# A change to a kernel

A Trainium2 kernel in Tile. Each change is traced through the code before it is run; then its result is given, and at the end why.

## The inputs

From the reference program:

~~~python
kernel_name = 'mk_decoder_preln_d1_seqx_r4_e43b97'
~~~

The reference program's inputs, by name, type and shape:

~~~text
x: float32 [16, 112, 512]
ctx_2048: float32 [16, 375, 512]
mask_BxS2_ik0: int32 [16, 375]
L0_attn_Wq: float32 [512, 512]
L0_attn_Wk: float32 [512, 512]
L0_attn_Wv: float32 [512, 512]
L0_attn_Wo: float32 [512, 512]
L0_attn_Wdown: float32 [32, 32]
L0_attn_Wup: float32 [32, 32]
L0_xattn_Wq: float32 [512, 512]
L0_xattn_bq: float32 [512]
L0_xattn_Wk: float32 [512, 512]
L0_xattn_bk: float32 [512]
L0_xattn_Wv: float32 [512, 512]
L0_xattn_bv: float32 [512]
L0_xattn_Wo: float32 [512, 512]
L0_xattn_bo: float32 [512]
L0_xattn_ln_gamma: float32 [512]
L0_xattn_ln_beta: float32 [512]
L0_xattn_residual_scale: float32 []
L0_ffn_W1: float32 [2048, 512]
L0_ffn_W2: float32 [512, 2048]
L0_ffn_W3: float32 [2048, 512]
~~~

## The kernel

This version passes the check below. Parts that the changes do not touch are left out, as marked.

~~~python
import math
from contextlib import ExitStack
import concourse.bass as bass
import concourse.tile as tile
from concourse import mybir
from concourse.bass import ds, ts
from concourse.masks import make_identity
from concourse._compat import with_exitstack
F32 = mybir.dt.float32
I32 = mybir.dt.int32
U8 = mybir.dt.uint8
AF = mybir.ActivationFunctionType
ALU = mybir.AluOpType
AX = mybir.AxisListType
P = 128
B, S, D = 16, 112, 512
S2 = 375
NT = B * S
TT = NT // P
C = D // P
H, DH = 16, 32
HG = 4
KC = 3
KP = S2 // KC
FF = 2048
FC = FF // P
GB = 4
GT = GB * S
NG = B // GB
EPS = 1e-5
LIM = 1e4
SCALE = 1.0 / math.sqrt(DH)
CLIP = 50.0 * math.sqrt(DH)
FB = 2 * P
# ... lines 35 to 62 left out
):
    nc = tc.nc
    keep = ctx.enter_context(tc.tile_pool(name="keep", bufs=1))
    ps = ctx.enter_context(tc.tile_pool(name="ps", bufs=2, space=bass.MemoryType.PSUM))
    def psum(tag, bufs, shape):
        return ps.tile(shape, F32, tag=tag, bufs=bufs, name=tag)
    ident = keep.tile([P, P], F32, name="ident")
    make_identity(nc, ident)
    eps_t = keep.tile([P, 1], F32, name="eps_t")
    nc.gpsimd.memset(eps_t, EPS)
    ones = keep.tile([P, DH], F32, name="ones")
    nc.gpsimd.memset(ones, 1.0)
    xr = keep.tile([P, TT, D], F32, name="xr")
    xyT = keep.tile([P, C, NT], F32, name="xyT")
# ... lines 77 to 79 left out
    lnp = both.enter_context(tc.tile_pool(name="lnp", bufs=2))
    def ln_stats(src, mv, k):
        st = lnp.tile([P, 6], F32, tag="st", name="st")
        nc.vector.bn_stats(st, src)
        nc.vector.bn_aggr(mv[:, k, :], st)
    def ln_rstd(mv, n):
        rstd = lnp.tile([P, TT], F32, tag="rstd", name="rstd")
        nc.scalar.activation(rstd[:, :n], mv[:, :n, 1], AF.Sqrt, bias=eps_t)
        nc.vector.reciprocal(rstd[:, :n], rstd[:, :n])
        return rstd
    def normalise(dst, src, mv, rstd, k):
        nc.vector.tensor_scalar(
            dst, src, mv[:, k, 0:1], rstd[:, k : k + 1], op0=ALU.subtract, op1=ALU.mult
        )
    def nan_clean(dst, src, fin):
        nc.gpsimd.tensor_scalar(dst, src, LIM, -LIM, op0=ALU.min, op1=ALU.max)
        nc.vector.tensor_scalar(fin, src, 0.0, 0.0, op0=ALU.mult, op1=ALU.is_equal)
        nc.vector.scalar_tensor_tensor(
            dst, in0=src, scalar=0.0, in1=dst, op0=ALU.max, op1=ALU.min
        )
        nc.vector.copy_predicated(dst, fin, src)
    def nan_clean_bounded(dst, src):
        nc.gpsimd.tensor_scalar(dst, src, LIM, -LIM, op0=ALU.min, op1=ALU.max)
        nc.vector.scalar_tensor_tensor(
            dst, in0=src, scalar=0.0, in1=dst, op0=ALU.max, op1=ALU.min
        )
    def to_features(src, t):
        tr = psum("mm", 2, [P, C, P])
        for c in range(C):
            nc.tensor.transpose(tr[:, c, :], src[:, ts(c, P)], ident)
        nc.scalar.copy(xyT[:, :, ts(t, P)], tr)
    def project_tokens(w, t):
        acc = psum("mm", 2, [P, D])
        for c in range(C):
            nc.tensor.matmul(
                acc, xyT[:, c, ts(t, P)], w[:, c, :], start=(c == 0), stop=(c == C - 1)
            )
        return acc
    def score_pair(rows):
        t = psum("sc", 2, [P, 2, 512])
        return t, t[:rows, :, : HG * S].rearrange("p i (j s) -> p i j s", j=HG)
    def weighted_values(y, sums, v, es, first, last):
        n = v.shape[0]
        for j in range(C):
# ... lines 124 to 136 left out
    def store_features(y, sums, b, scale):
        r = lnp.tile([P, C, S], F32, tag="r", name="r", bufs=1)
        nc.vector.reciprocal(r, sums)
        nc.vector.scalar_tensor_tensor(
            xyT[:, :, ts(b, S)], in0=y, scalar=scale, in1=r, op0=ALU.mult, op1=ALU.mult
        )
    def whole_tiles(g):
        return range((g * GT) // P, ((g + 1) * GT) // P)
    xw = both.enter_context(tc.tile_pool(name="xw", bufs=1))
    w_xq = xw.tile([P, C, D], F32, name="w_xq")
    w_xk = xw.tile([P, C, D], F32, name="w_xk")
    w_xv = xw.tile([P, C, D], F32, name="w_xv")
    w_xo = xw.tile([P, C, D], F32, name="w_xo")
    with ExitStack() as scope:
        sw = scope.enter_context(tc.tile_pool(name="sw", bufs=1))
        wq = sw.tile([P, C, D], F32, name="wq")
        wk = sw.tile([P, C, D], F32, name="wk")
        wv = sw.tile([P, C, D], F32, name="wv")
        wo = sw.tile([P, C, D], F32, name="wo")
        bd_down = sw.tile([P, P], F32, name="bd_down")
        bd_up = sw.tile([P, P], F32, name="bd_up")
# ... lines 158 to 162 left out
        with tc.tile_pool(name="raw", bufs=2) as raw:
            for src, dst in ((a_wq, wq), (a_wk, wk), (a_wv, wv), (a_wo_t, wo)):
                w = raw.tile([P, C, D], F32, tag="w", name="w")
# ... lines 166 to 182 left out
        qk = scope.enter_context(tc.tile_pool(name="qk", bufs=2))
        att = scope.enter_context(tc.tile_pool(name="att", bufs=4))
        mv1 = lnp.tile([P, TT, 2], F32, tag="mv", name="mv1")
# ... lines 186 to 188 left out
        for t in range(TT):
            xn = lnp.tile([P, D], F32, tag="xn", name="xn")
            normalise(xn, xr[:, t, :], mv1, rstd1, t)
            to_features(xn, t)
        for g in range(NG):
            qT = qk.tile([P, C, GT], F32, tag="qT", name="qT")
            kT = qk.tile([P, C, GT], F32, tag="kT", name="kT")
# ... lines 196 to 208 left out
            for bl in range(GB):
# ... lines 210 to 219 left out
                v = att.tile([S, H, DH], F32, tag="v", name="v", bufs=5)
                nc.scalar.copy(v.rearrange("p h r -> p (h r)"), acc[:S, :])
                vs.append(v)
            for bl in range(GB):
# ... lines 224 to 236 left out
                for _, sc in scs:
                    mx = att.tile([S, 2, HG], F32, tag="mx", name="mx")
                    nc.vector.tensor_reduce(mx, sc, AX.X, ALU.max)
                    e = att.tile([S, 2, HG, S], F32, tag="e", name="e", bufs=3)
# ... lines 241 to 244 left out
                    for i in range(2):
# ... lines 246 to 248 left out
                        eT = att.tile([S, HG, S], F32, tag="eT", name="eT", bufs=8)
# ... lines 250 to 256 left out
            mv = lnp.tile([P, TT, 2], F32, tag="mv", name="mv2")
# ... lines 258 to 262 left out
            for k, t in enumerate(tiles):
                xn = lnp.tile([P, D], F32, tag="xn", name="xn")
                normalise(xn, xr[:, t, :], mv, rstd, k)
                hs = lnp.tile([P, D], F32, tag="hs", name="hs")
                nan_clean_bounded(hs, xn)
                to_features(hs, t)
    with ExitStack() as scope:
        xc = scope.enter_context(tc.tile_pool(name="xc", bufs=1))
        xp = scope.enter_context(tc.tile_pool(name="xp", bufs=2))
        bq = xc.tile([P, C], F32, name="bq")
        bk = xc.tile([P, C], F32, name="bk")
        nc.scalar.dma_start(out=bq, in_=c_bq)
        nc.scalar.dma_start(out=bk, in_=c_bk)
        rows = {}
        for name, src in (("bv", c_bv), ("bo", c_bo), ("gamma", c_gamma), ("beta", c_beta)):
            rows[name] = xc.tile([P, D], F32, name=name)
            nc.scalar.dma_start(out=rows[name], in_=src.partition_broadcast(P))
        rs = xc.tile([P, 1], F32, name="rs")
        nc.scalar.dma_start(out=rs, in_=c_rs.partition_broadcast(P))
        nc.vector.tensor_scalar(rs, rs, 0.0, 0.3, op0=ALU.max, op1=ALU.min)
        mi = xc.tile([KP, B * KC], I32, name="mi")
        nc.scalar.dma_start(out=mi, in_=mask_t)
        hi = xc.tile([KP, B * KC], F32, name="hi")
        nc.vector.tensor_scalar(hi, mi, 0.5, 2.0 * CLIP, op0=ALU.is_gt, op1=ALU.mult)
        nc.vector.tensor_scalar(hi, hi, -CLIP, None, op0=ALU.add)
        zero = xc.tile([KP, B * KC], F32, name="zero")
        nc.vector.tensor_scalar(zero, hi, 0.0, None, op0=ALU.min)
        def queries(g):
            qT = xp.tile([P, C, GT], F32, tag="qT", name="qT")
            for j in range(C):
                acc = psum("mm", 2, [P, D])
                for c in range(C):
                    nc.tensor.matmul(
                        acc[:, :GT],
                        w_xq[:, c, ts(j, P)],
                        xyT[:, c, ts(g, GT)],
                        start=(c == 0),
                        stop=(c == C - 1),
                    )
                raw = xp.tile([P, GT], F32, tag="qraw", name="raw")
                nc.scalar.activation(raw, acc[:, :GT], AF.Identity, bias=bq[:, j : j + 1])
                fin = xp.tile([P, GT], U8, tag="qfin", name="fin")
                nan_clean(qT[:, j, :], raw, fin)
            return qT
        def keys_values(b):
            craw = xp.tile([P, C, S2], F32, tag="craw", name="craw", bufs=1)
            nc.sync.dma_start(out=craw, in_=ctx_t[b])
            cT = xp.tile([P, C, S2], F32, tag="cT", name="cT")
            for half in range(2):
                fin = xp.tile([P, 2, S2], U8, tag="cfin", name="fin")
                nan_clean(cT[:, ts(half, 2), :], craw[:, ts(half, 2), :], fin)
            kT = xp.tile([P, C, S2], F32, tag="kT", name="kT")
            for half in range(2):
                raw = xp.tile([P, 2, S2], F32, tag="kraw", name="raw")
# ... lines 317 to 330 left out
                fin = xp.tile([P, 2, S2], U8, tag="cfin", name="fin")
                nan_clean(kT[:, ts(half, 2), :], raw, fin)
            v = xp.tile([KP, KC, H, DH], F32, tag="v", name="v")
            for kc in range(KC):
# ... lines 335 to 343 left out
                raw = xp.tile([KP, H, DH], F32, tag="vraw", name="raw")
# ... lines 345 to 347 left out
                fin = xp.tile([KP, H, DH], U8, tag="vfin", name="fin")
                nan_clean(v[:, kc, :, :], raw, fin)
            return kT, v
        def attend(b, qT, kT, v):
# ... lines 352 to 354 left out
            for kc in range(KC):
# ... lines 356 to 368 left out
                for _, sc in scs:
                    e = xp.tile([KP, 2, HG, S], F32, tag="e", name="e", bufs=5)
# ... lines 371 to 383 left out
        for g in range(NG):
# ... lines 385 to 391 left out
            mvd = lnp.tile([P, TT, 2], F32, tag="mv", name="mvd")
            deltas = []
            for k, t in enumerate(tiles):
                acc = project_tokens(w_xo, t)
                raw = lnp.tile([P, D], F32, tag="xn", name="raw")
                nc.vector.tensor_tensor(raw, acc, rows["bo"], ALU.add)
                d = xp.tile([P, D], F32, tag="d", name="d", bufs=4)
                fin = lnp.tile([P, D], U8, tag="fin", name="fin")
# ... lines 400 to 404 left out
            mv = lnp.tile([P, TT, 2], F32, tag="mv", name="mv3")
# ... lines 406 to 408 left out
                nc.gpsimd.tensor_tensor(d, d, rows["gamma"], ALU.mult)
# ... lines 410 to 413 left out
            for k, t in enumerate(tiles):
                xn = lnp.tile([P, D], F32, tag="hs", name="xn")
# ... lines 416 to 418 left out
    fw = ctx.enter_context(tc.tile_pool(name="fw", bufs=1))
    w1 = fw.tile([P, C, FF], F32, name="w1")
    w3 = fw.tile([P, C, FF], F32, name="w3")
    w2 = fw.tile([P, FC, D], F32, name="w2")
# ... lines 423 to 428 left out
    hp = ctx.enter_context(tc.tile_pool(name="hp", bufs=2))
    with tc.tile_pool(name="had", bufs=2) as had:
        h_a = had.tile([P, P], F32, tag="h", name="h_a")
        nc.vector.tensor_copy(h_a, ident)
        n = 1
        while n < P:
            h_b = had.tile([P, P], F32, tag="h", name="h_b")
# ... lines 436 to 441 left out
        for c in range(FC):
            raw = had.tile([P, D], F32, tag="raw", name="raw")
# ... lines 444 to 448 left out
        while n < FC:
            for m in range(0, FC, 2 * n):
                for u in range(0, n, 2):
# ... lines 452 to 454 left out
                    diff = had.tile([P, 2, D], F32, tag="diff", name="diff")
# ... lines 456 to 459 left out
    for f in range(NT // FB):
        hT = hp.tile([P, FC, FB], F32, tag="hT", name="hT")
        for c in range(FC):
# ... lines 463 to 472 left out
            gate = hp.tile([P, FB], F32, tag="gate", name="gate")
            nc.scalar.activation(gate, up[:, 0, :FB], AF.Silu)
            nc.vector.tensor_tensor(hT[:, c, :], up[:, 1, :FB], gate, ALU.mult)
        for k in range(FB // P):
# ... lines 477 to 482 left out
            o = hp.tile([P, D], F32, tag="o", name="o")
            nc.vector.tensor_tensor(o, acc, xr[:, t, :], ALU.add)
            nc.sync.dma_start(out=out[ts(t, P), :], in_=o)
class Filler:
    def __init__(self):
        self.queue = []
        self.owed = 0.0
    def add(self, *pieces):
        self.queue.extend(pieces)
    def fill(self, us):
        self.owed += us
        while self.queue and self.owed > 0:
            took = next(self.queue[0], None)
            if took is None:
                self.queue.pop(0)
            else:
                self.owed -= took
    def drain(self):
        self.owed = 0.0
        self.fill(1e9)
        self.owed = 0.0
@with_exitstack
def finite_layer(
    ctx: ExitStack,
    tc: tile.TileContext,
# ... lines 508 to 511 left out
    a_wq: bass.AP,
    a_wk: bass.AP,
    a_wv: bass.AP,
    a_wo_t: bass.AP,
# ... lines 516 to 532 left out
):
    nc = tc.nc
    keep = ctx.enter_context(tc.tile_pool(name="keep", bufs=1))
    banks = ExitStack()
    ps = {"": banks.enter_context(tc.tile_pool(name="ps", bufs=2, space=bass.MemoryType.PSUM))}
    wt = ctx.enter_context(tc.tile_pool(name="wt", bufs=8))
    ln = ctx.enter_context(tc.tile_pool(name="ln", bufs=2))
    ev = ExitStack()
    bigp = ev.enter_context(tc.tile_pool(name="bigp", bufs=4))
    evp = ev.enter_context(tc.tile_pool(name="evp", bufs=4))
    def psum(tag, shape, bufs=2):
        return ps[""].tile(shape, F32, tag=tag, bufs=bufs, name=tag)
    def weight(name):
        return wt.tile([P, C, D], F32, tag="w", name=name)
    def big(name):
        return bigp.tile([P, C, GT], F32, tag="big", name=name)
    def pair(name, tag="e", bufs=3):
        return evp.tile([P, 2, HG, S], F32, tag=tag, name=name, bufs=bufs)
    def values(name):
        return evp.tile([P, H, DH], F32, tag="v", name=name, bufs=5)
    def row(name):
        return ln.tile([P, D], F32, tag="row", name=name, bufs=4)
    raws = [weight(n) for n in ("raw_q", "raw_k", "raw_v")]
    wq, wk, wv, wo = (weight(n) for n in ("wq", "wk", "wv", "wo"))
    xk = weight("xk")
    def load_weight(w, src):
        nc.sync.dma_start(out=w, in_=src.rearrange("(c p) n -> p c n", p=P))
    xr = keep.tile([P, TT, D], F32, name="xr")
    def load_x(tiles):
        n = len(tiles)
        nc.sync.dma_start(
            out=xr[:, tiles[0] : tiles[0] + n, :],
            in_=x[ds(tiles[0] * P, n * P), :].rearrange("(t p) n -> p t n", p=P),
        )
    read = [range(0, 4), range(4, 7), range(7, 11), range(11, 14)]
    whole = [range((g * GT) // P, ((g + 1) * GT) // P) for g in range(NG)]
    small = keep.tile([P, 2, DH], F32, name="small")
    nc.scalar.dma_start(out=small[:, 0, :], in_=a_down.unsqueeze(0).to_broadcast([HG, DH, DH]))
    nc.gpsimd.dma_start(out=small[:, 1, :], in_=a_up_t.unsqueeze(0).to_broadcast([HG, DH, DH]))
    load_x(read[0])
    load_weight(raws[0], a_wq)
    load_weight(raws[1], a_wk)
    load_weight(raws[2], a_wv)
    load_x(read[1])
    load_weight(wo, a_wo_t)
    load_x(read[2])
    load_x(read[3])
    load_weight(xk, c_wk_t)
    ident = keep.tile([P, P], F32, name="ident")
    make_identity(nc, ident)
    ones = keep.tile([P, P], F32, name="ones")
    nc.gpsimd.memset(ones, 1.0)
    bd = [keep.tile([P, P], F32, name=f"bd{k}") for k in range(2)]
    bdm = [keep.tile([P, P], F32, name=f"bdm{k}") for k in range(2)]
    for k in range(2):
        nc.gpsimd.memset(bd[k], 0.0)
        for i in range(HG):
            nc.scalar.copy(bd[k][ts(i, DH), ts(i, DH)], small[ts(i, DH), k, :])
    xyT = keep.tile([P, C, NT], F32, name="xyT")
    seen = keep.tile([P, 4 * TT * 2 + (B + B // 2) * C], F32, name="seen")
    mv = seen[:, : 4 * TT * 2].rearrange("p (l t s) -> p l t s", l=4, s=2)
    ssq = seen[:, 4 * TT * 2 :].rearrange("p (b j) -> p b j", j=C)
    bq = keep.tile([P, C], F32, name="bq")
    bk = keep.tile([P, C], F32, name="bk")
    bv = keep.tile([P, C], F32, name="bv")
    nc.gpsimd.dma_start(out=bq, in_=c_bq)
    nc.gpsimd.dma_start(out=bk, in_=c_bk)
    nc.gpsimd.dma_start(out=bv, in_=c_bv.rearrange("(c p) -> p c", p=P))
    rows = {}
    for name, src in (("bo", c_bo), ("gamma", c_gamma)):
        rows[name] = keep.tile([P, D], F32, name=name)
        nc.gpsimd.dma_start(out=rows[name], in_=src.partition_broadcast(P))
    rs = keep.tile([P, 1], F32, name="rs")
    nc.gpsimd.dma_start(out=rs, in_=c_rs.partition_broadcast(P))
    nc.gpsimd.tensor_scalar(rs, rs, 0.0, 0.3, op0=ALU.max, op1=ALU.min)
    rs2 = keep.tile([P, 1], F32, name="rs2")
    nc.gpsimd.tensor_tensor(rs2, rs, rs, ALU.mult)
    mi = keep.tile([KP, B * KC], I32, name="mi")
    nc.gpsimd.dma_start(out=mi, in_=mask_t)
    hi = keep.tile([KP, B * KC], F32, name="hi")
    nc.gpsimd.tensor_scalar(hi, mi, 0.5, 2.0 * CLIP, op0=ALU.is_gt, op1=ALU.mult)
    nc.gpsimd.tensor_scalar(hi, hi, -CLIP, None, op0=ALU.add)
    def stats(src, l, t):
        st = ln.tile([P, 6], F32, tag="st", name="st")
        nc.vector.bn_stats(st, src)
        nc.vector.bn_aggr(mv[:, l, t, :], st)
    def rstd_of(l, tiles, scale=1.0):
        n = len(tiles)
        t = ln.tile([P, 4, HG], F32, tag="rstd", name="rstd", bufs=4)
        v, u, y = (t[:, k, :n] for k in range(3))
        nc.vector.tensor_scalar(
            v, mv[:, l, tiles[0] : tiles[-1] + 1, 1], scale, EPS, op0=ALU.mult, op1=ALU.add
        )
        nc.vector.tensor_scalar(
            u.bitcast(I32), v.bitcast(I32), 1, None, op0=ALU.logical_shift_right
        )
        nc.vector.tensor_scalar(
            y.bitcast(I32), u.bitcast(I32), -1, 0x5F3759DF, op0=ALU.mult, op1=ALU.add
        )
        for _ in range(3):
            nc.vector.scalar_tensor_tensor(u, in0=y, scalar=-0.5, in1=y, op0=ALU.mult, op1=ALU.mult)
            nc.vector.tensor_tensor(u, u, v, ALU.mult)
            nc.vector.scalar_tensor_tensor(y, in0=u, scalar=1.5, in1=y, op0=ALU.add, op1=ALU.mult)
        return y
    def normalised(l, tiles, rstd, k):
        xn = row("xn")
        t = tiles[k]
        nc.vector.tensor_scalar(
            xn,
            xr[:, t, :],
            mv[:, l, t, 0:1],
            rstd[:, k : k + 1],
            op0=ALU.subtract,
            op1=ALU.mult,
        )
        return xn
    class Norm:
        def __init__(self, l, tiles):
            self.l, self.tiles = l, tiles
        def start(self, with_stats):
            if with_stats:
                for t in self.tiles:
                    stats(xr[:, t, :], self.l, t)
            self.rstd = rstd_of(self.l, self.tiles)
            self.xn = [
                normalised(self.l, self.tiles, self.rstd, k) for k in range(len(self.tiles))
            ]
        def begin(self):
            self.start(True)
            yield 0.0
        def transposes(self):
            for k, t in enumerate(self.tiles):
                tr = psum("mm", [P, C, P])
                for c in range(C):
                    nc.tensor.transpose(tr[:, c, :], self.xn[k][:, ts(c, P)], ident)
                nc.scalar.copy(xyT[:, :, ts(t, P)], tr)
                yield 0.5
            if self.l == 1:
                beta = row("beta")
                nc.gpsimd.dma_start(out=beta, in_=c_beta.partition_broadcast(P))
                for t in self.tiles:
                    nc.gpsimd.tensor_tensor(xr[:, t, :], xr[:, t, :], beta, ALU.add)
    def block_products(k):
        tr = psum("mm", [P, C, P])
        nc.tensor.transpose(tr[:, 0, :], bd[k], ident)
        nc.scalar.copy(bd[k], tr[:, 0, :])
        nc.tensor.matmul(tr[:, 1, :], bd[0], bd[k], start=True, stop=True)
        nc.scalar.copy(bdm[k], tr[:, 1, :])
        yield 0.5
    def fold(dst, src, block):
        for m in range(C):
            acc = psum("mm", [P, D])
            for j in range(C):
                if block is None:
                    nc.tensor.transpose(acc[:, ts(j, P)], src[:, j, ts(m, P)], ident)
                else:
                    nc.tensor.matmul(
                        acc[:, ts(j, P)], src[:, j, ts(m, P)], block, start=True, stop=True
                    )
            nc.scalar.copy(dst[:, m, :], acc)
            yield 0.9
    def features(dst, w, src, n, bias=None):
        for j in range(C):
            acc = psum("mm", [P, D])
            for c in range(C):
                nc.tensor.matmul(
                    acc[:, :n], w[:, c, ts(j, P)], src[:, c, :], start=(c == 0), stop=(c == C - 1)
                )
            if bias is None:
                nc.scalar.copy(dst[:, j, :n], acc[:, :n])
            else:
                nc.scalar.activation(
                    dst[:, j, :n], acc[:, :n], AF.Identity, bias=bias[:, j : j + 1]
                )
            yield n * 4 / 600.0
    def squares(src, n, k):
        for j in range(C):
            junk = ln.tile([P, GT], F32, tag="r", name="junk")
            nc.vector.tensor_tensor_reduce(
                junk[:, :n],
                src[:, j, :n],
                src[:, j, :n],
                1.0,
                0.0,
                ALU.mult,
                ALU.add,
                ssq[:, k, j : j + 1],
            )
    def token_rows(dst, w, src):
        n = src.shape[2]
        acc = psum("mm", [P, D])
        for c in range(C):
            nc.tensor.matmul(
                acc[:n, :], src[:, c, :], w[:, c, :], start=(c == 0), stop=(c == C - 1)
            )
        nc.scalar.copy(dst[:n].rearrange("p h r -> p (h r)"), acc[:n, :])
    def project(w, t):
        acc = psum("mm", [P, D])
        for c in range(C):
            nc.tensor.matmul(
                acc, xyT[:, c, ts(t, P)], w[:, c, :], start=(c == 0), stop=(c == C - 1)
            )
        return acc
    def scores(k_of, q_of, rows_):
        scs = [psum("sc", [P, 2, 512]) for _ in range(2)]
        views = [
            s[:rows_, :, : HG * S].rearrange("p i (j s) -> p i j s", j=HG) for s in scs
        ]
        for j in range(C):
            for i in range(HG):
                nc.tensor.matmul(
                    views[i // 2][:, i % 2, j, :], k_of(i, j), q_of(i, j), start=True, stop=True
                )
        return views
    def weighted_values(y, v, es, first, last):
        n = v.shape[0]
        for j in range(C):
            for i in range(HG):
                nc.tensor.matmul(
                    y[ts(i, DH), j, :],
                    v[:, HG * j + i, :],
                    es[i // 2][:n, i % 2, j, :],
                    start=first and j == 0,
                    stop=last,
                    skip_group_check=True,
                )
    def key_sums(sums, es, n):
        for i in range(HG):
            nc.tensor.matmul(
                sums[ts(i, DH), :, :], ones[:n, :DH], es[i // 2][:n, i % 2], start=True, stop=True
            )
    class Pending:
        def __init__(self):
            self.kept = None
        def put(self, *kept):
            self.kept = kept
        def store(self):
            if self.kept is None:
                return
            y, sums, b, scale = self.kept
            self.kept = None
            r = ln.tile([P, C, S], F32, tag="r", name="r")
            nc.vector.reciprocal(r, sums)
            nc.vector.scalar_tensor_tensor(
                xyT[:, :, ts(b, S)], in0=y, scalar=scale, in1=r, op0=ALU.mult, op1=ALU.mult
            )
    pending = Pending()
    class Group:
        def __init__(self, g):
            self.g, self.v = g, []
        def queries(self):
            self.q = big("qT")
            yield from features(self.q, wq, xyT[:, :, ts(self.g, GT)], GT)
        def keys(self):
            self.k = big("kT")
            yield from features(self.k, wk, xyT[:, :, ts(self.g, GT)], GT)
        def values(self, bls):
            for bl in bls:
                v = values("v")
                token_rows(v[:S], wv, xyT[:, :, ds(self.g * GT + bl * S, S)])
                self.v.append(v)
                yield 3.5
    def after_self(tiles, norm):
        for t in tiles:
            acc = project(wo, t)
            nc.vector.tensor_tensor(xr[:, t, :], acc, xr[:, t, :], ALU.add)
            stats(xr[:, t, :], norm.l, t)
            yield 3.5
        norm.start(False)
    def self_attention(b, grp, f, us):
        bl = b % GB
        scs = scores(
            lambda i, j: grp.q[ds(i * DH, DH), j, ts(bl, S)],
            lambda i, j: grp.k[ds(i * DH, DH), j, ts(bl, S)],
            S,
        )
        es = []
        for sc in scs:
            mx = ln.tile([S, 2, HG], F32, tag="mx", name="mx")
            nc.vector.reduce_max(mx, sc, axis=AX.X)
            e = pair("e", "es", 3)[:S]
            behind = nc.vector.tensor_tensor(
                e, sc, mx.unsqueeze(3).to_broadcast([S, 2, HG, S]), ALU.subtract
            )
            nc.scalar.activation(e, e, AF.Exp, scale=SCALE)
            es.append(e)
        with tc.issue_after(behind.ins):
            pending.store()
        f.fill(0.35 * us)
        eTs = []
        for e, share in zip(es, (0.2, 0.2)):
            tr = psum("sc", [P, 2, 512])
            trv = tr[:S, :, : HG * S].rearrange("p i (j s) -> p i j s", j=HG)
            for i in range(2):
                for j in range(C):
                    nc.tensor.transpose(trv[:, i, j, :], e[:, i, j, :], ident[:S, :S])
            eT = pair("eT")
            nc.scalar.copy(eT[:S], trv)
            eTs.append(eT)
            f.fill(share * us)
        y = psum("ys", [P, C, S])
        sums = psum("ys", [P, C, S])
        weighted_values(y, grp.v[bl][:S], eTs, True, True)
        key_sums(sums, eTs, S)
        pending.put(y, sums, b, 1.0)
        f.drain()
    class Keys:
        def __init__(self, b):
            self.b, self.v = b, []
            self.c = big("cT")
            nc.sync.dma_start(out=self.c[:, :, :S2], in_=ctx_t[b])
        def keys(self):
            self.k = big("kT")
            yield from features(self.k, xk, self.c[:, :, :S2], S2, bk)
            squares(self.k, S2, self.b)
        def values(self):
            for kc in range(KC):
                v = values("v")
                token_rows(v[:KP], xv, self.c[:, :, ts(kc, KP)])
                self.v.append(v)
                yield 3.5
    class Queries:
        def __init__(self, n):
            self.n = n
        def pieces(self):
            self.q = evp.tile([P, C, 2 * S], F32, tag="q", name="q", bufs=2)
            yield from features(self.q, xq, xyT[:, :, ts(self.n, 2 * S)], 2 * S, bq)
            squares(self.q, 2 * S, B + self.n)
    def output_bias():
        rep = row("rep")
        repv = rep.rearrange("p (c m) -> p c m", c=C)
        for c in range(C):
            nc.gpsimd.tensor_scalar(repv[:, c, :], ones, bv[:, c : c + 1], None, op0=ALU.mult)
        yield 0.0
        acc = psum("mm", [P, D])
        for c in range(C):
            nc.tensor.matmul(
                acc, repv[:, c, :], xo[:, c, :], start=(c == 0), stop=(c == C - 1)
            )
        nc.vector.tensor_tensor(rows["bo"], acc, rows["bo"], ALU.add)
        yield 3.5
    def after_cross(tiles, norm):
        ds_ = []
        for t in tiles:
            acc = project(xo, t)
            d = row("d")
            nc.vector.tensor_tensor(d, acc, rows["bo"], ALU.add)
            stats(d, 2, t)
            ds_.append(d)
            yield 3.5
        rstd = rstd_of(2, tiles, rs2)
        nc.vector.tensor_scalar(rstd, rstd, rs, None, op0=ALU.mult)
        for k, t in enumerate(tiles):
            d = ds_[k]
            nc.vector.scalar_tensor_tensor(
                d,
                in0=d,
                scalar=mv[:, 2, t, 0:1],
                in1=rows["gamma"],
                op0=ALU.subtract,
                op1=ALU.mult,
            )
            nc.vector.scalar_tensor_tensor(
                xr[:, t, :],
                in0=d,
                scalar=rstd[:, k : k + 1],
                in1=xr[:, t, :],
                op0=ALU.mult,
                op1=ALU.add,
            )
            stats(xr[:, t, :], norm.l, t)
        norm.start(False)
    class Cross:
        def __init__(self):
            self.late = None
        def step(self, b, kc, q, keys, f, us):
            scs = scores(
                lambda i, j: keys.k[ds(i * DH, DH), j, ts(kc, KP)],
                lambda i, j: q[ds(i * DH, DH), j, ts(b % 2, S)],
                KP,
            )
            n = b * KC + kc
            late = self.late
            es = []
            self.late = (b, kc, keys.v[kc][:KP], es)
            for i, sc in enumerate(scs):
                e = pair("es", "es", 3) if kc == 0 else pair("e")
                self.clip = nc.vector.tensor_scalar(
                    e[:KP], sc, -CLIP, hi[:, n : n + 1], op0=ALU.max, op1=ALU.min
                ).ins
                nc.scalar.activation(e[:KP], e[:KP], AF.Exp, scale=SCALE)
                es.append(e)
                if i == 0:
# ... lines 926 to 928 left out
            f.fill(us)
        def weigh(self, late):
            if late is None:
                return
            b, kc, v, es = late
            if kc == 0:
                self.y = psum("ys", [P, C, S])
                self.es = es
            weighted_values(self.y, v, es, kc == 0, kc == KC - 1)
        def add(self, late, i):
            if late is not None and late[1] > 0:
                total = self.es[i][:KP]
                nc.vector.tensor_tensor(total, total, late[3][i][:KP], ALU.add)
        def divide(self, late):
            if late is not None and late[1] == KC - 1:
                sums = psum("ys", [P, C, S])
                key_sums(sums, self.es, KP)
                pending.put(self.y, sums, late[0], 1.0 / (1.0 + 1e-8))
                pending.store()
    UNITS = FC // 2
    dram = ctx.enter_context(
        tc.tile_pool(name="dram", bufs=1, space=bass.MemoryType.DRAM)
    )
    blocks = [
        [dram.tile([P, 8, 2, P], F32, name=f"blocks{u}_{i}") for i in range(2)]
# ... lines 954 to 956 left out
    def block_tile(name):
        return weight(name).rearrange("p c (k m) -> p (c k m)", m=P).rearrange(
            "p (s k m) -> p s k m", s=8, k=2
        )
    def weight_sums(u):
        tiles = []
# ... lines 963 to 982 left out
    def load_blocks(u, i):
        o = block_tile("f")
        nc.sync.dma_start(out=o, in_=blocks[u][i])
        return o
    class Pass:
        def __init__(self, n):
            self.n = n
            self.b = [
                [xyT[:, ts(d, 2), ds((2 * n + k) * GT, GT)] for k in range(2)] for d in range(2)
            ]
# ... lines 993 to 1005 left out
        def start(self):
            self.h = fw.tile([P, FC, 2 * GT], F32, tag="hT", name="hT")
        def hidden(self, c, half):
            return self.h[:, c, ts(half, GT)]
        def products(self, u, i):
            o = load_blocks(u, i)
            (b11, b12), (b21, b22) = self.b
            if i == 0:
                bank_a, bank_b, bank_c, bank_d = (
                    psum("gate", [P, D], 4)[:, :GT] for _ in range(4)
                )
            else:
                bank_a, bank_b = (psum("mm", [P, D])[:, :GT] for _ in range(2))
                bank_c, bank_d = (psum("ys", [P, D])[:, :GT] for _ in range(2))
            def product(bank, s, t, first):
                for k in range(2):
                    nc.tensor.matmul(
                        bank,
                        o[:, s, k, :],
                        t[:, k, :],
                        start=first and k == 0,
                        stop=k == 1,
                        skip_group_check=True,
                    )
            def temp(name):
                return fw.tile([P, GT], F32, tag=name, name=name)
            add = nc.vector.tensor_tensor
            lo, hi_ = u, u + UNITS
            product(bank_a, 0, b11, True)
            u2 = temp(f"u2{i}")
            nc.scalar.copy(u2, bank_a)
            product(bank_b, 5, self.t2, True)
            add(u2, bank_b, u2, ALU.add)
            product(bank_c, 6, self.t3, True)
            u3 = temp(f"u3{i}")
            add(u3, bank_c, u2, ALU.add)
            product(bank_d, 4, self.t1, True)
            c22 = u3 if i == 0 else self.hidden(hi_, 1)
            add(c22, bank_d, u3, ALU.add)
            product(bank_a, 1, b21, False)
            product(bank_c, 3, self.t4, False)
            c21 = temp("c21") if i == 0 else self.hidden(hi_, 0)
            add(c21, bank_c, u2, ALU.add)
            product(bank_d, 7, b22, False)
            c12 = u2 if i == 0 else self.hidden(lo, 1)
            add(c12, bank_d, u2, ALU.add)
            if i == 0:
                c11 = temp("c11")
                nc.scalar.activation(c11, bank_a, AF.Silu)
                for c in (c22, c21, c12):
                    nc.scalar.activation(c, c, AF.Silu)
                self.gates = c11, c22, c21, c12
            else:
                c11, g22, g21, g12 = self.gates
                add(self.hidden(lo, 0), bank_a, c11, ALU.mult)
                for c, g in ((c22, g22), (c21, g21), (c12, g12)):
                    add(c, c, g, ALU.mult)
    pe = ctx.enter_context(tc.manual_schedule(engines={mybir.EngineType.PE}))
    f = Filler()
    n1 = [Norm(0, r) for r in read]
    n2 = [Norm(1, r) for r in whole]
    n3 = [Norm(3, r) for r in whole]
    grp = [Group(g) for g in range(NG)]
    n1[0].start(True)
    f.add(block_products(0), fold(wq, raws[0], bdm[0]), n1[0].transposes(), grp[0].queries())
    f.add(fold(wk, raws[1], None), grp[0].keys())
    f.add(block_products(1), fold(wv, raws[2], bdm[1]), grp[0].values(range(GB)))
    f.drain()
    xv = weight("xv")
    xq = weight("xq")
    xo = weight("xo")
    kv = []
    def lay(b, us, *pieces):
        f.add(*pieces)
        self_attention(b, grp[b // GB], f, us)
    n1[1].start(True)
    lay(0, 13, n1[1].transposes(), grp[1].queries())
    lay(1, 12, grp[1].keys())
    lay(2, 11, grp[1].values(range(2)))
    load_weight(xv, c_wv_t)
    load_weight(xq, c_wq_t)
    load_weight(xo, c_wo_t)
    n1[2].start(True)
    lay(3, 9, n1[2].transposes(), grp[1].values(range(2, GB)))
    lay(4, 10, after_self(whole[0], n2[0]))
    lay(5, 12, grp[2].queries())
    lay(6, 14, grp[2].keys(), n2[0].transposes())
    n1[3].start(True)
    lay(7, 16, n1[3].transposes(), grp[2].values(range(GB)))
    lay(8, 14, after_self(whole[1], n2[1]))
    lay(9, 12, grp[3].queries())
    lay(10, 14, grp[3].keys(), n2[1].transposes())
    lay(11, 14, grp[3].values(range(GB)))
    kv.append(Keys(0))
    lay(12, 14, after_self(whole[2], n2[2]), output_bias())
    lay(13, 12, kv[0].keys(), n2[2].transposes())
    lay(14, 11, kv[0].values())
    kv.append(Keys(1))
    qs = [Queries(n) for n in range(B // 2)]
    lay(15, 10, qs[0].pieces())
    pending.store()
    cross = Cross()
    n3w = None
    passes = [Pass(n) for n in range(2)]
    prepared = []
    for b in range(B):
        g, bl = divmod(b, GB)
        us = 0.0
        if b + 2 < B:
            kv.append(Keys(b + 2))
        if b + 1 < B:
            f.add(kv[b + 1].keys())
            us += 20.5
        if bl == 0:
            if g == 0:
                f.add(after_self(whole[3], n2[3]))
            elif g < 3:
                f.add(after_cross(whole[g - 1], n3[g - 1]))
            us += 13.0 if g < 3 else 0.0
        if bl == 2 and g < 3:
            f.add(n2[3].transposes() if g == 0 else n3[g - 1].transposes())
            us += 2.0
        if b + 1 < B:
            if b % 2:
                f.add(qs[(b + 1) // 2].pieces())
                us += 6.0
            f.add(kv[b + 1].values())
        if b == B - 1:
            f.add(after_cross(whole[2], n3[2]))
            us += 10.5
        if 1 <= b <= UNITS + 1:
            for sums in prepared[-1:]:
                next(sums)
            if b <= UNITS:
                prepared.append(weight_sums(b - 1))
                next(prepared[-1])
        if b == B - 1:
            passes[0].token_sums()
        for kc in range(KC):
            cross.step(b, kc, qs[b // 2].q, kv[b], f, us / KC)
        f.drain()
    cross.weigh(cross.late)
    cross.add(cross.late, 0)
    cross.add(cross.late, 1)
    cross.divide(cross.late)
    ev.close()
    banks.close()
    ps[""] = ctx.enter_context(
        tc.tile_pool(name="psf", bufs=2, space=bass.MemoryType.PSUM, reuse_waits="tile")
    )
    fw = ctx.enter_context(tc.tile_pool(name="fw", bufs=1, reuse_waits="tile"))
# ... lines 1157 to 1190 left out
    def output(p):
        chunks = [c for u in range(UNITS) for c in (u, u + UNITS)]
        per = 2 * GT // P
        for k in range(per):
            t = p.n * per + k
            acc = psum("mm", [P, D])
            for c in chunks:
# ... lines 1198 to 1203 left out
                )
            o = row("o")
            nc.vector.tensor_tensor(o, acc, xr[:, t, :], ALU.add)
            nc.sync.dma_start(out=out[ts(t, P), :], in_=o)
    had = hadamard()
    def run(*pieces):
        for p in pieces:
            for _ in p:
                pass
    p = passes[0]
    p.start()
    p.products(0, 0)
    run(n3[2].transposes(), after_cross(whole[3], n3[3]))
    p.products(0, 1)
    for u in range(1, UNITS):
        for i in range(2):
            if (u, i) == (1, 1):
                run(n3[3].transposes())
            elif u > 1:
                for _ in range(6):
                    next(had, None)
            p.products(u, i)
    for _ in had:
        pass
    good = ln.tile([P, seen.shape[1]], F32, tag="good", name="good", bufs=1)
    nc.vector.tensor_scalar(good, seen, 0.0, 0.0, op0=ALU.mult, op1=ALU.is_equal)
    count = ln.tile([P, 1], F32, tag="count", name="count", bufs=1)
    nc.vector.tensor_reduce(count, good, axis=AX.X, op=ALU.min)
    total = psum("ys", [P, C, S])
    nc.tensor.matmul(total[:1, 0, :1], count, ones[:, :1], start=True, stop=True)
    nc.vector.tensor_scalar(unfit, total[:1, 0, :1], P - 0.5, None, op0=ALU.is_lt)
    output(p)
    p = passes[1]
# ... lines 1237 to 1243 left out
def decoder_layer(ctx: ExitStack, tc: tile.TileContext, *args):
    nc = tc.nc
    flag = ctx.enter_context(tc.tile_pool(name="flag", bufs=1))
    unfit = flag.tile([1, 1], I32, name="unfit")
    finite_layer(tc, unfit, *args)
    with tc.If(nc.values_load(unfit, min_val=0, max_val=1, skip_runtime_bounds_check_because="a comparison gives 0 or 1") > 0):
        general_layer(tc, *args)
def kernel(**inputs):
# ... lines 1252 to 1282 left out
    for name, v in laid.items():
        v = np.ascontiguousarray(v)
        arrays[f"in_{name}"] = v
        args.append(
            nc.dram_tensor(
# ... lines 1288 to 1290 left out
    args.append(nc.dram_tensor("out_y", (NT, D), F32, kind="ExternalOutput").ap())
# ... lines 1292 to 1296 left out
~~~

## The check

Each version is built for the chip and then run in the instruction-level simulator with its race detector on. The run must end, and the outputs must be finite and agree with the reference within bounds. A version can fail by a data race, a semaphore race, a deadlock, NaN or inf, wrong values, a read of memory that it has not written, or a refusal by the build. The simulator fills memory that was never written with NaN and refuses most reads of bytes that still belong to an earlier tile. Tile gives a tile its slot at its first write; tiles of one tag take their slots in the order in which the code first writes them, while other ready work may be reordered; a deadlock over slots is found when the kernel is built.

## Change 1, to the kernel above

~~~diff
--- before.py
+++ after.py
@@ -1,3 +1,4 @@
+import itertools
 import math
 from contextlib import ExitStack
 import concourse.bass as bass
@@ -501,6 +502,13 @@
         self.owed = 0.0
         self.fill(1e9)
         self.owed = 0.0
+def mixed(a, b):
+    a, b = iter(a), iter(b)
+    while True:
+        took = [next(p, None) for p in (a, b)]
+        if took[0] is None and took[1] is None:
+            return
+        yield sum(t for t in took if t is not None)
 @with_exitstack
 def finite_layer(
     ctx: ExitStack,
@@ -570,8 +578,8 @@
     nc.scalar.dma_start(out=small[:, 0, :], in_=a_down.unsqueeze(0).to_broadcast([HG, DH, DH]))
     nc.gpsimd.dma_start(out=small[:, 1, :], in_=a_up_t.unsqueeze(0).to_broadcast([HG, DH, DH]))
     load_x(read[0])
+    load_weight(raws[1], a_wk)
     load_weight(raws[0], a_wq)
-    load_weight(raws[1], a_wk)
     load_weight(raws[2], a_wv)
     load_x(read[1])
     load_weight(wo, a_wo_t)
@@ -584,10 +592,18 @@
     nc.gpsimd.memset(ones, 1.0)
     bd = [keep.tile([P, P], F32, name=f"bd{k}") for k in range(2)]
     bdm = [keep.tile([P, P], F32, name=f"bdm{k}") for k in range(2)]
+    diag = ln.tile([P, (4 * TT * 2 + (B + B // 2) * C)], F32, tag="good", name="diag", bufs=1)
+    diag = diag[:, :P].rearrange("p (i d) -> p i d", i=HG)
+    nc.gpsimd.memset(diag, 0.0)
+    for i in range(HG):
+        nc.gpsimd.memset(diag[ts(i, DH), i, :], 1.0)
     for k in range(2):
-        nc.gpsimd.memset(bd[k], 0.0)
-        for i in range(HG):
-            nc.scalar.copy(bd[k][ts(i, DH), ts(i, DH)], small[ts(i, DH), k, :])
+        nc.vector.tensor_tensor(
+            bd[k].rearrange("p (i d) -> p i d", i=HG),
+            diag,
+            small[:, k, :].unsqueeze(1).to_broadcast([P, HG, DH]),
+            ALU.mult,
+        )
     xyT = keep.tile([P, C, NT], F32, name="xyT")
     seen = keep.tile([P, 4 * TT * 2 + (B + B // 2) * C], F32, name="seen")
     mv = seen[:, : 4 * TT * 2].rearrange("p (l t s) -> p l t s", l=4, s=2)
@@ -698,13 +714,15 @@
                 nc.tensor.matmul(
                     acc[:, :n], w[:, c, ts(j, P)], src[:, c, :], start=(c == 0), stop=(c == C - 1)
                 )
+                if c == 1:
+                    yield n * 2 / 600.0
             if bias is None:
                 nc.scalar.copy(dst[:, j, :n], acc[:, :n])
             else:
                 nc.scalar.activation(
                     dst[:, j, :n], acc[:, :n], AF.Identity, bias=bias[:, j : j + 1]
                 )
-            yield n * 4 / 600.0
+            yield n * 2 / 600.0
     def squares(src, n, k):
         for j in range(C):
             junk = ln.tile([P, GT], F32, tag="r", name="junk")
@@ -725,14 +743,20 @@
             nc.tensor.matmul(
                 acc[:n, :], src[:, c, :], w[:, c, :], start=(c == 0), stop=(c == C - 1)
             )
+            if c == 1:
+                yield 1.75
         nc.scalar.copy(dst[:n].rearrange("p h r -> p (h r)"), acc[:n, :])
-    def project(w, t):
+        yield 1.75
+    def project(w, t, into):
         acc = psum("mm", [P, D])
         for c in range(C):
             nc.tensor.matmul(
                 acc, xyT[:, c, ts(t, P)], w[:, c, :], start=(c == 0), stop=(c == C - 1)
             )
-        return acc
+            if c == 1:
+                yield 1.75
+        into(acc)
+        yield 1.75
     def scores(k_of, q_of, rows_):
         scs = [psum("sc", [P, 2, 512]) for _ in range(2)]
         views = [
@@ -789,15 +813,14 @@
         def values(self, bls):
             for bl in bls:
                 v = values("v")
-                token_rows(v[:S], wv, xyT[:, :, ds(self.g * GT + bl * S, S)])
                 self.v.append(v)
-                yield 3.5
+                yield from token_rows(v[:S], wv, xyT[:, :, ds(self.g * GT + bl * S, S)])
     def after_self(tiles, norm):
         for t in tiles:
-            acc = project(wo, t)
-            nc.vector.tensor_tensor(xr[:, t, :], acc, xr[:, t, :], ALU.add)
+            yield from project(
+                wo, t, lambda acc: nc.vector.tensor_tensor(xr[:, t, :], acc, xr[:, t, :], ALU.add)
+            )
             stats(xr[:, t, :], norm.l, t)
-            yield 3.5
         norm.start(False)
     def self_attention(b, grp, f, us):
         bl = b % GB
@@ -848,9 +871,8 @@
         def values(self):
             for kc in range(KC):
                 v = values("v")
-                token_rows(v[:KP], xv, self.c[:, :, ts(kc, KP)])
                 self.v.append(v)
-                yield 3.5
+                yield from token_rows(v[:KP], xv, self.c[:, :, ts(kc, KP)])
     class Queries:
         def __init__(self, n):
             self.n = n
@@ -871,37 +893,43 @@
             )
         nc.vector.tensor_tensor(rows["bo"], acc, rows["bo"], ALU.add)
         yield 3.5
-    def after_cross(tiles, norm):
-        ds_ = []
-        for t in tiles:
-            acc = project(xo, t)
-            d = row("d")
-            nc.vector.tensor_tensor(d, acc, rows["bo"], ALU.add)
-            stats(d, 2, t)
-            ds_.append(d)
-            yield 3.5
-        rstd = rstd_of(2, tiles, rs2)
-        nc.vector.tensor_scalar(rstd, rstd, rs, None, op0=ALU.mult)
-        for k, t in enumerate(tiles):
-            d = ds_[k]
-            nc.vector.scalar_tensor_tensor(
-                d,
-                in0=d,
-                scalar=mv[:, 2, t, 0:1],
-                in1=rows["gamma"],
-                op0=ALU.subtract,
-                op1=ALU.mult,
-            )
-            nc.vector.scalar_tensor_tensor(
-                xr[:, t, :],
-                in0=d,
-                scalar=rstd[:, k : k + 1],
-                in1=xr[:, t, :],
-                op0=ALU.mult,
-                op1=ALU.add,
-            )
-            stats(xr[:, t, :], norm.l, t)
-        norm.start(False)
+    class AfterCross:
+        def __init__(self, tiles, norm):
+            self.tiles, self.norm, self.d = tiles, norm, []
+        def projections(self):
+            for t in self.tiles:
+                d = row("d")
+                self.d.append(d)
+                yield from project(
+                    xo, t, lambda acc: nc.vector.tensor_tensor(d, acc, rows["bo"], ALU.add)
+                )
+                stats(d, 2, t)
+        def finish(self):
+            rstd = rstd_of(2, self.tiles, rs2)
+            nc.vector.tensor_scalar(rstd, rstd, rs, None, op0=ALU.mult)
+            for k, t in enumerate(self.tiles):
+                d = self.d[k]
+                nc.vector.scalar_tensor_tensor(
+                    d,
+                    in0=d,
+                    scalar=mv[:, 2, t, 0:1],
+                    in1=rows["gamma"],
+                    op0=ALU.subtract,
+                    op1=ALU.mult,
+                )
+                nc.vector.scalar_tensor_tensor(
+                    xr[:, t, :],
+                    in0=d,
+                    scalar=rstd[:, k : k + 1],
+                    in1=xr[:, t, :],
+                    op0=ALU.mult,
+                    op1=ALU.add,
+                )
+                stats(xr[:, t, :], self.norm.l, t)
+            self.norm.start(False)
+        def pieces(self):
+            yield from self.projections()
+            self.finish()
     class Cross:
         def __init__(self):
             self.late = None
@@ -1048,7 +1076,7 @@
             add(c21, bank_c, u2, ALU.add)
             product(bank_d, 7, b22, False)
             c12 = u2 if i == 0 else self.hidden(lo, 1)
-            add(c12, bank_d, u2, ALU.add)
+            self.last = add(c12, bank_d, u2, ALU.add).ins
             if i == 0:
                 c11 = temp("c11")
                 nc.scalar.activation(c11, bank_a, AF.Silu)
@@ -1066,10 +1094,16 @@
     n2 = [Norm(1, r) for r in whole]
     n3 = [Norm(3, r) for r in whole]
     grp = [Group(g) for g in range(NG)]
+    warm = psum("sc", [P, 2, 512])
+    for k in range(20):
+        nc.tensor.transpose(warm[:, 0, ts(k % HG, P)], ident, ident)
     n1[0].start(True)
-    f.add(block_products(0), fold(wq, raws[0], bdm[0]), n1[0].transposes(), grp[0].queries())
-    f.add(fold(wk, raws[1], None), grp[0].keys())
-    f.add(block_products(1), fold(wv, raws[2], bdm[1]), grp[0].values(range(GB)))
+    f.add(mixed(fold(wk, raws[1], None), block_products(0)))
+    f.add(mixed(fold(wq, raws[0], bdm[0]), n1[0].transposes()), grp[0].queries())
+    f.drain()
+    n1[1].start(True)
+    f.add(mixed(grp[0].keys(), block_products(1)))
+    f.add(mixed(fold(wv, raws[2], bdm[1]), n1[1].transposes()), grp[0].values(range(GB)))
     f.drain()
     xv = weight("xv")
     xq = weight("xq")
@@ -1078,31 +1112,30 @@
     def lay(b, us, *pieces):
         f.add(*pieces)
         self_attention(b, grp[b // GB], f, us)
-    n1[1].start(True)
-    lay(0, 13, n1[1].transposes(), grp[1].queries())
+    lay(0, 12, grp[1].queries())
     lay(1, 12, grp[1].keys())
-    lay(2, 11, grp[1].values(range(2)))
+    lay(2, 11, grp[1].values(range(3)))
     load_weight(xv, c_wv_t)
     load_weight(xq, c_wq_t)
     load_weight(xo, c_wo_t)
     n1[2].start(True)
-    lay(3, 9, n1[2].transposes(), grp[1].values(range(2, GB)))
-    lay(4, 10, after_self(whole[0], n2[0]))
+    lay(3, 7, mixed(grp[1].values(range(3, GB)), n1[2].transposes()))
+    lay(4, 10.5, after_self(whole[0], n2[0]))
     lay(5, 12, grp[2].queries())
-    lay(6, 14, grp[2].keys(), n2[0].transposes())
+    lay(6, 13.5, mixed(grp[2].keys(), n2[0].transposes()))
     n1[3].start(True)
-    lay(7, 16, n1[3].transposes(), grp[2].values(range(GB)))
+    lay(7, 15.5, mixed(grp[2].values(range(GB)), n1[3].transposes()))
     lay(8, 14, after_self(whole[1], n2[1]))
     lay(9, 12, grp[3].queries())
-    lay(10, 14, grp[3].keys(), n2[1].transposes())
+    lay(10, 14, mixed(grp[3].keys(), n2[1].transposes()))
     lay(11, 14, grp[3].values(range(GB)))
     kv.append(Keys(0))
-    lay(12, 14, after_self(whole[2], n2[2]), output_bias())
-    lay(13, 12, kv[0].keys(), n2[2].transposes())
-    lay(14, 11, kv[0].values())
+    lay(12, 14, output_bias(), after_self(whole[2], n2[2]))
+    lay(13, 11.5, mixed(kv[0].keys(), n2[2].transposes()))
+    lay(14, 10.5, kv[0].values())
     kv.append(Keys(1))
     qs = [Queries(n) for n in range(B // 2)]
-    lay(15, 10, qs[0].pieces())
+    lay(15, 6, qs[0].pieces())
     pending.store()
     cross = Cross()
     n3w = None
@@ -1120,18 +1153,20 @@
             if g == 0:
                 f.add(after_self(whole[3], n2[3]))
             elif g < 3:
-                f.add(after_cross(whole[g - 1], n3[g - 1]))
+                f.add(AfterCross(whole[g - 1], n3[g - 1]).pieces())
             us += 13.0 if g < 3 else 0.0
-        if bl == 2 and g < 3:
-            f.add(n2[3].transposes() if g == 0 else n3[g - 1].transposes())
-            us += 2.0
         if b + 1 < B:
             if b % 2:
                 f.add(qs[(b + 1) // 2].pieces())
                 us += 6.0
-            f.add(kv[b + 1].values())
+            if bl == 2 and g < 3:
+                f.add(mixed(kv[b + 1].values(), (n2[3] if g == 0 else n3[g - 1]).transposes()))
+                us += 2.0
+            else:
+                f.add(kv[b + 1].values())
         if b == B - 1:
-            f.add(after_cross(whole[2], n3[2]))
+            after = [AfterCross(whole[g], n3[g]) for g in (2, 3)]
+            f.add(after[0].projections())
             us += 10.5
         if 1 <= b <= UNITS + 1:
             for sums in prepared[-1:]:
@@ -1213,18 +1248,21 @@
     p = passes[0]
     p.start()
     p.products(0, 0)
-    run(n3[2].transposes(), after_cross(whole[3], n3[3]))
+    with tc.issue_after(p.last):
+        after[0].finish()
     p.products(0, 1)
+    late = itertools.chain(
+        n3[2].transposes(), after[1].pieces(), itertools.repeat(None, 6), n3[3].transposes()
+    )
     for u in range(1, UNITS):
         for i in range(2):
-            if (u, i) == (1, 1):
-                run(n3[3].transposes())
-            elif u > 1:
-                for _ in range(6):
+            if u > 2:
+                for _ in range(6 + (u > 3)):
                     next(had, None)
+            for _ in range(4 if u == 1 else 2):
+                next(late, None)
             p.products(u, i)
-    for _ in had:
-        pass
+    run(late, had)
     good = ln.tile([P, seen.shape[1]], F32, tag="good", name="good", bufs=1)
     nc.vector.tensor_scalar(good, seen, 0.0, 0.0, op0=ALU.mult, op1=ALU.is_equal)
     count = ln.tile([P, 1], F32, tag="count", name="count", bufs=1)
~~~

### Trace

1. The hunks, in diff order.
 - `import itertools`, and `mixed(a, b)`: alternates two generators and yields the sum of their costs.
 - Load order: `raws[1]` now comes before `raws[0]`.
 - `diag`: a tile of pool `ln`, tag "good", bufs=1. `bd[k]` becomes a product of `diag` and `small` on the Vector engine.
 - `features`, `token_rows`, `project`: a yield after `c == 1`, with the "mm" PSUM tile half accumulated. `project` hands `acc` to `into`.
 - `values`, `after_self`: follow that shape.
 - `AfterCross`: `projections` and `finish` split; `d` is tag "row", bufs=4.
 - `self.last` in `products`.
 - `warm`: 20 transposes into one "sc" tile.
 - Start-up and `lay` calls reordered and mixed.
 - Cross loop: transposes mixed with `kv[b + 1].values()`; at b = 15 only `after[0].projections()`.
 - Tail: `finish` under `issue_after`, then chain `late` stepped between calls of `p.products`.

2. `diag` and `bd`. The tile has 4·14·2 + 24·4 = 208 floats, and `good` has `seen.shape[1]` = 208, so the tag does not grow. The memsets set `diag[ts(i, DH), i, :]` to 1 after zeroing the whole tile. Then bd[32i+r, 32i+d] = small[32i+r, k, d] and the rest is 0·small, which is zero for finite weights. `small` is filled on all 128 partitions by the two DMAs of shape [4, 32, 32]. Both SBUF inputs start at partition 0, so the different-quadrant hazard does not arise. `good` waits for the slot after the two products, which are far earlier. This closes.

3. Start-up order. `block_products(0)` runs beside `fold(wk, raws[1], None)`, which needs no block. `fold(wq, raws[0], bdm[0])` is queued after that mixture ends. `grp[0].queries()` reads xyT tokens 0..447, and tiles 0..3 cover 0..511. `block_products(1)` still follows k = 0, so its `bd[0]` is already transposed. `fold(wv, ...)` comes after it. `n1[1]` needs 3 rows from the 4 that `n1[0]` freed by transposes already issued. The order holds.

4. `mixed` and "mm" with 2 slots. Take `mixed(keys, transposes)`. Round 1 writes half of acc0, then all of tr0 and its copy. Round 2 ends acc0 and copies it, then tr1. Round 3 starts acc1. At most one tile stays open across a yield, and the partner finishes its own before yielding. Each `acc` is [128, 512] fp32, one 2 KiB bank, so a start flag in another bank clears nothing here; the Trainium skill's PSUM page puts the cleared region at the one bank holding the output. In the attention steps the other tiles are "sc" and "ys", so a half-done `acc` blocks nothing there.

5. Tag "v", 5 slots. Lay 2 now writes three values of group 1. Group 0 has slots 0..3; group 1 takes 4, then 0 and 1, whose readers are the weighings of b = 0 and b = 1, both earlier on the Tensor engine. The fourth, in lay 3, takes the slot of b = 2. Lay 7 needs b = 4, 5, 6 weighed, all done. In the Cross loop with us = 20.5, keys cost 10, so the third value comes in the last kc. No wait points forward.

6. Tag "row" at b = 15. `whole[2]` is range(896//128, 1344//128) = range(7, 10), three tiles, so d7..d9 hold three rows. `finish` updates all three `d` before `norm.start(False)` writes three `xn`; the second takes the row of d7, last read earlier on the Vector engine. The lambdas read `d` and `t` within their own iteration. No cycle is found here.

7. The chain `late`. How many items has it given before each `p.products`? `n3[2].transposes()` yields 3 times: T7, T8, T9. `after[1].pieces()` covers range(10, 14) and yields twice a tile: P10a, P10b, ... P13b, where "a" stands after c = 1 with `acc` open.
 - u=1, i=0: four steps: T7, T8, T9, P10a. Then `products(1, 0)`, whose banks are `psum("gate", [P, D], 4)`. acc10 stays open in "mm", harmless there.
 - u=1, i=1: four steps: P10b, P11a, P11b, P12a. Then `products(1, 1)`.

8. `products(1, 1)` with acc12 open. For i = 1: `bank_a, bank_b = (psum("mm", [P, D])[:, :GT] for _ in range(2))`. `psum` has `bufs=2` by default, and it draws from `psf` here. acc12 has been written at c = 0 and c = 1 and holds one slot. Its c = 2, c = 3 and `into(acc)` are emitted at the next `next(late)`, in u=2, i=0, after all of `products(1, 1)`.
 `product(bank_a, 0, b11, True)` takes the other slot once acc11 has been added into its `d`. Then `product(bank_b, 5, self.t2, True)` needs a second slot. Can bank_a give one up? It is written again by `product(bank_a, 1, b21, False)`, after `bank_b`, and read last by `add(self.hidden(lo, 0), bank_a, c11, ALU.mult)`. Those come after `bank_b` in the code.

9. Can the Tensor engine pull the rest of acc12 ahead? `tc.manual_schedule(engines={mybir.EngineType.PE})` was entered before, and by its name keeps that engine in code order. In that order, bank_b's matmul waits for acc12's slot, and acc12's last two matmuls stand behind bank_b's matmul. That is a cycle, whatever the other engines do. The old code ran `after_cross(whole[3], n3[3])` to its end before `products(0, 1)`, so nothing was open then.

10. Other places. At u=2: P12b, P13a precede the "gate" call; P13b and `finish` precede `products(2, 1)`, where nothing would be open. `warm` writes a full "sc" bank slice repeatedly and nothing reads it. Lines of `hadamard`, `token_sums` and `weight_sums` are left out and do not bear on the cycle.

11. Weighing. Steps 2 to 6 close. Step 8 gives a circular wait on the two "mm" slots, fixed by the counts 4 + 4 against 3 + 8 items and independent of timing. It rests on the Tensor engine keeping code order. Since slot deadlocks are found at build, the forecast is that the build reports a deadlock at `bank_b` of `products(1, 1)`.

Verdict before the run: it deadlocks (chance of passing: 6 in 100).

### Result

The version deadlocked.

~~~text
DeadlockException: Deadlock detected!
Tile f_6381 (needed by I-6382, InstDMACopy from kernel.py::1013) is waiting for a slot of tag 'w' of pool 'wt' (bufs=8); all of that tag's slots are held by f_6176, f_6218, f_6313, t_5781, t_5782, w2_6359, w2_6373, xo_445.
Tile mm_6179 (needed by I-6186, InstMatmult from kernel.py::1050) is waiting for a slot of tag 'mm' (without tag= or offset=, a tile's tag is its name) of pool 'psf' (bufs=2); all of that tag's slots are held by mm_6173, mm_6178.
If the tiles on a line above must be live at the same time, raise bufs= for their tag or give some of them another tag.
  line 1330, in kernel: with tile.TileContext(nc) as tc:
~~~

## Trying a fix

Step 8 found this fault: `mm_6179` is `bank_b` of `products(1, 1)`, `mm_6178` is `bank_a`, and `mm_6173` is tile 12's half-written `acc`. The tag 'w' line is likely downstream. The repair must give `late` an odd cumulative count before every `i == 1` call through tile 13.

~~~diff
--- before.py
+++ after.py
@@ -1260,5 +1260,5 @@
                 for _ in range(6 + (u > 3)):
                     next(had, None)
-            for _ in range(4 if u == 1 else 2):
+            for _ in range(3 + i if u == 1 else 2):
                 next(late, None)
             p.products(u, i)
~~~

The cumulative counts become 3, 7, 9 and 11, so each call of `products` finds the projections of tiles 10 to 13 closed. `finish` moves to the step before `products(3, 0)`; items 18 to 21, the last transposes, still fit before `products(5, 0)`. The main risk is tag 'w' of 8 slots, shared by the blocks, `xo` and `w2` tiles of left-out `hadamard`. `xo` is last read before `products(2, 1)`, which makes a second cycle unlikely. Chance of passing: 88 in 100.

The patched version passed the check.

The run confirms that the build no longer deadlocks; it does not time the version, and it was not run on a chip. The patch cures the fault. It gives up having tile 10's first half written before `products(1, 0)` and tile 13's before `products(2, 0)`. Each cumulative count is one lower than before, so items 4, 8 and every later even-numbered one of `late`, `finish` and two of the last transposes among them, are emitted one call of `products` later. The try's "must give `late` an odd cumulative count" is too strict: 0, 2, or 12 and more would also leave nothing open. The forecast's worry over `hadamard` guessed at left-out lines.

## Why change 1 failed

The deciding rule, from code and message: a tile open across a yield keeps its slot, so a consumer that needs more slots of that tag at once than the open tiles leave, here both of two, must not be emitted there when the tile's last matmuls come after it in the Tensor engine's kept order.

The passing kernel ran `after_cross(whole[3], n3[3])` to its end before `p.products(0, 1)`, and its `project` had no yield.

On a chip. The build stops while the instructions are being ordered, so no program exists and nothing reaches a chip.

The trace in hindsight. The forecast was right. Steps 7, 8 and 9 decided it, and they hold.

Step 2 is false in "after zeroing the whole tile": `diag` is rebound to `diag[:, :P]` first, so 128 of the 208 columns are cleared. The product reads only those, so its finding stands.

Step 9 inferred from the name `manual_schedule` that the Tensor engine keeps code order; the reported deadlock supports that. The sums of steps 5 and 6 agree with the code, and the patched version passes with those lines unchanged.

To carry over. When a generator gains a yield between a PSUM tile's first and last matmul, count the `next` calls to find what is emitted at that yield, and check whether it needs more slots of the same tag at once than the open tiles leave.
